# A change to a kernel

A Trainium2 kernel in raw Bass. Each change is traced through the code before it is run; then its result is given, and at the end why.

## The inputs

From the reference program:

~~~python
kernel_name = 'mk_seq_preln_d2_jaxref_r8_5f078e'
~~~

The reference program's inputs, by name, type and shape:

~~~text
L0_attn_x: float32 [4, 1024, 128]
L0_attn_Wq: float32 [1024, 128]
L0_attn_Wk: float32 [1024, 128]
L0_attn_Wv: float32 [1024, 128]
L0_attn_Wo: float32 [128, 1024]
L0_ffn_gate_w: float32 [8, 128]
L0_ffn_gate_b: float32 [8]
L0_ffn_expert_bias: float32 [8]
L0_ffn_w1: float32 [8, 128, 512]
L0_ffn_b1: float32 [8, 512]
L0_ffn_w2: float32 [8, 512, 128]
L0_ffn_b2: float32 [8, 128]
L1_attn_wq: float32 [128, 128]
L1_attn_w_down: float32 [128, 64]
L1_attn_wk_up: float32 [64, 128]
L1_attn_wv_up: float32 [64, 128]
L1_attn_wo: float32 [128, 128]
L1_ffn_gate_w: float32 [8, 128]
L1_ffn_w1: float32 [8, 128, 352]
L1_ffn_w2: float32 [8, 352, 128]
L1_ffn_w3: float32 [8, 128, 352]
L1_ffn_sw1: float32 [128, 192]
L1_ffn_sw2: float32 [192, 128]
L1_ffn_sw3: float32 [128, 192]
~~~

## The kernel

This version passes the check below. Parts that the changes do not touch are left out, as marked.

~~~python
from contextlib import ExitStack
import concourse.bass as bass
from concourse import mybir
ACT = mybir.ActivationFunctionType
ALU = mybir.AluOpType
AX_X = mybir.AxisListType.X
F32 = mybir.dt.float32
F32R = mybir.dt.float32r
BF16 = mybir.dt.bfloat16
I32 = mybir.dt.int32
U32 = mybir.dt.uint32
P = 128
D = 128
BATCH, SEQ = 4, 1024
TILES = SEQ // P
TOKENS = BATCH * SEQ
ALL_TILES = TOKENS // P
HALF = 512
LN_EPS = 1e-5
def ge(eng, sem, value):
    if isinstance(value, int) and value <= 0:
        return
    eng.wait_ge(sem, value)
def of(dram, index):
    if isinstance(index, int):
        return dram[index]
    names = "abcde"[:len(dram.shape) - 1]
    rest = " ".join(names[1:])
    return dram[bass.ds(index, 1)].rearrange(f"z {' '.join(names)} -> (z {names[0]}) {rest}")
class Kit:
    def __init__(self, nc, ctx, passed):
        self.nc, self.ctx, self.passed = nc, ctx, passed
    def scope(self, ctx):
        return Kit(self.nc, ctx, self.passed)
    def sb(self, name, shape, dt=F32):
        return self.ctx.enter_context(self.nc.sbuf_tensor(name, shape, dt))
    def ps(self, name, shape, dt=F32):
        return self.ctx.enter_context(self.nc.psum_tensor(name, shape, dt))
    def ge_apart(self, eng, sem, value):
# ... lines 40 to 176 stand in the diff
        for j in range(TILES):
            lead = max(0, j * P - half * HALF)
            if lead >= HALF:
                continue
            chunks.append((half, j, HALF - lead, at))
            at += 2 * (HALF - lead)
    return chunks, at
CHUNKS, P_COLS = chunk_plan()
# ... lines 185 to 191 stand in the diff
    DH = P // 2
    SEQ_BITS = PAIRS.bit_length() - 1
    with ExitStack() as ctx:
        k = kit.scope(ctx)
        xt = k.sb("a0_xt", [P, SEQ])
        xh = k.sb("a0_xh", [P, 2 * SEQ], F32R)
        xl = k.sb("a0_xl", [P, 2 * SEQ], F32R)
# ... lines 199 to 203 left out
        stage = k.sb("a0_stage", [P, 2, 2, SEQ], F32R)
        q_st = [k.sb(f"a0_q{i}", [P, 2, SEQ], F32R) for i in range(2)]
        kh_st = [k.sb(f"a0_kh{i}", [P, 2, SEQ], F32R) for i in range(2)]
        kl_st = [k.sb(f"a0_kl{i}", [P, 2, SEQ], F32R) for i in range(2)]
# ... lines 208 to 213 stand in the diff
        ot = k.sb("a0_ot", [P, SEQ])
# ... lines 215 to 220 stand in the diff
        wv_loaded = [sem(f"a0_wv_loaded{i}") for i in range(2)]
        wo_loaded = [sem(f"a0_wo_loaded{i}") for i in range(2)]
        w_high, w_split = sem("a0_w_high"), sem("a0_w_split")
        NAMES = ["k0", "k1", "q0", "q1", "v0", "v1"]
        proj = {n: sem(f"a0_proj_{n}") for n in NAMES}
        evac = {n: sem(f"a0_evac_{n}") for n in NAMES}
        high = {n: sem(f"a0_high_{n}") for n in NAMES[:4]}
        stacked = sem("a0_stacked")
        scored, tanh_done, exp_done, masked = (sem(f"a0_{n}") for n in ("scored", "tanh", "exp", "masked"))
        pv_done = [sem(f"a0_pv{i}") for i in range(2)]
        added = sem("a0_added")
        summed, recip, r_high, r_split = (sem(f"a0_{n}") for n in ("summed", "recip", "r_high", "r_split"))
# ... lines 233 to 241 left out
        xflat = x[:].rearrange("p t d -> p (t d)")
        def exists(u):
            return not isinstance(u, int) or 0 <= u < UNITS
        def chunk_of(buffer, i, cols=None):
            _, _, width, at = CHUNKS[i]
            a, b = cols or (0, width)
            return buffer[:, at:at + 2 * width].rearrange("p (h q) -> p h q", h=2)[:, :, a:b]
        def load_unit(sp, n, p):
            if not exists(n):
                return
            kit.ge_apart(sp, w_split, n - 1)
            sp.dma_start(w[p][:], of(w_dram, n & (PAIRS - 1))[:, 0:2, :]).then_inc(w_loaded[p], 16)
# ... lines 254 to 259 stand in the diff
            src = of(xt_dram, ((n >> SEQ_BITS) + 1) & (BATCH - 1))
            to = ((n + TILES) & (2 * TILES - 1)) * P
            for part_, x_ in ((1, xh), (2, xl)):
                sp.dma_start(x_[:, bass.ds(to, P)].bitcast(F32), src[part_][:, bass.ds(tile * P, P)])\
                    .then_inc(x_loaded, 16)
# ... lines 265 to 274 stand in the diff
                sp.dma_start(wo[p][:], of(w_dram, u & (PAIRS - 1))[:, 3, :]).then_inc(wo_loaded[p], 16)
            n, pn = u + 1, 1 - p
            if exists(n):
                kit.ge_apart(sp, proj["v1"], n - 1)
                sp.dma_start(wv[pn][:], of(w_dram, n & (PAIRS - 1))[:, 2, :]).then_inc(wv_loaded[pn], 16)
                sg = stage[:].bitcast(F32)
                A, B = slice(0, DH), slice(DH, P)
                for what, first, second in (("k", "k0", "k1"), ("q", "q0", "q1")):
                    kit.ge_apart(sp, evac[first], n + 1)
                    kit.ge_apart(sp, evac[second], n + 1)
                    if what == "q":
# ... lines 286 to 292 left out
                    for st, to, h, frm, hl in moves:
                        sp.dma_start(st[to, h, :].bitcast(F32), sg[frm, row, hl, :]).then_inc(stacked, 16)
            load_xt(sp, u + 1)
        def split_w(pool, n, p):
# ... lines 297 to 302 left out
            nc.gpsimd.tensor_tensor(wl[p][:], w[p][:, 0:2, :], wh[p][:].bitcast(F32),
                                    ALU.subtract).then_inc(w_split, 1)
        def pool_step(pool, u, p):
            for g in DIAGONAL_GROUPS:
                if exists(u):
                    kit.ge_apart(pool, exp_done, u * len(GROUPS) + g + 1)
                    for i in range(*GROUPS[g]):
                        blk = chunk_of(prob[p], i, (0, P))
                        last = nc.gpsimd.affine_select(out=blk, in_=blk, compare_op=ALU.is_ge, fill=0.0, base=0,
                                                       pattern=[[0, 2], [1, P]], channel_multiplier=-1)
                    last.then_inc(masked, 1)
                if g == 0:
                    split_w(pool, u + 2, p)
        def act_high(act, n, name):
# ... lines 317 to 322 left out
            nc.scalar.copy(stage[:, which, 0, half * HALF:(half + 1) * HALF], misc[:, half, :])\
                .then_inc(high[name], 1)
        def act_v(act, u, p, half):
# ... lines 326 to 328 left out
            nc.scalar.copy(v[p][:, half * (TILES // 2):(half + 1) * (TILES // 2), :].rearrange("p t d -> p (t d)"),
                           misc[:, half, :]).then_inc(evac[f"v{half}"], 1)
        def act_out(act, m, half):
            if not exists(m):
                return
            act.wait_ge(pv_done[half], m + 1)
            ge(act, wo_done[half], m)
# ... lines 336 to 341 stand in the diff
            g = 0
            for i in range(0, NCH, 2):
                both = (i, i + 1)
                for c in both:
                    if exists(u):
                        width = CHUNKS[c][2]
                        act.wait_ge(scored, u * NCH + c + 1)
                        nc.scalar.activation(chunk_of(prob[p], c), score_ps[:, c % 2, :, 0:width], ACT.Tanh,
                                             scale=scale / clamp).then_inc(tanh_done, 1)
# ... lines 351 to 357 left out
                if i + 2 == GROUPS[g][1]:
                    if exists(u):
                        a, (_, _, width, at) = CHUNKS[GROUPS[g][0]][3], CHUNKS[i + 1]
                        act.wait_ge(tanh_done, u * NCH + i + 2)
                        nc.scalar.activation(prob[p][:, a:at + 2 * width], prob[p][:, a:at + 2 * width], ACT.Exp,
                                             scale=clamp).then_inc(exp_done, 1)
                    g += 1
        def pe_scores(pe, u, p, i):
# ... lines 366 to 370 left out
            for h in range(2):
                for st in (kh_st, kl_st):
                    last = nc.tensor.matmul(score_ps[:, i % 2, h, 0:width], st[p][:, h, j * P:(j + 1) * P],
                                            q_st[p][:, h, q0:q0 + width], start=st is kh_st, stop=st is kl_st)
            last.then_inc(scored, 1)
        def pe_pv(pe, m, p, i):
            half, j, width, _ = CHUNKS[i]
            g = [g for g, (a, b) in enumerate(GROUPS) if a == i]
            if g and g[0] in DIAGONAL_GROUPS:
                pe.wait_ge(masked, m * 2 + DIAGONAL_GROUPS.index(g[0]) + 1)
            elif g:
                pe.wait_ge(exp_done, m * len(GROUPS) + g[0] + 1)
# ... lines 383 to 388 stand in the diff
                                      v[p][:, j, h * DH:(h + 1) * DH], chunk_of(prob[p], i)[:, h, :],
                                      start=j == 0, stop=j == last_j)
            if j == last_j:
                mm.then_inc(pv_done[half], 1)
        def pe_qk(pe, n, p, name):
# ... lines 394 to 399 stand in the diff
               {"q0": n + 1, "q1": n + 1, "k1": n - 2}.get(name, 0))
            cols = bass.ds(((n >> SEQ_BITS) & 1) * SEQ + half * HALF, HALF)
            terms = [(wh, xh), (wh, xl), (wl, xh)]
            for t, (ws, xs) in enumerate(terms):
# ... lines 404 to 406 left out
        def pe_v(pe, n, p, half):
            if exists(n + 1):
                pe.wait_ge(evac[f"q{half}"], n + 2)
# ... lines 410 to 416 stand in the diff
                mm = nc.tensor.matmul(misc[:, half, t * P:(t + 1) * P], xt[:, tile * P:(tile + 1) * P],
                                      wv[p][:], start=True, stop=True)
            mm.then_inc(proj[f"v{half}"], 1)
        def pe_sum(pe, m):
# ... lines 421 to 425 left out
            for half in range(2):
                for h in range(2):
                    row = 32 * (2 * half + h)
                    mm = nc.tensor.matmul(misc[row:row + 32, 0, :], ones[:, 0:32],
# ... lines 430 to 452 left out
        def pe_step(pe, u, p):
# ... lines 454 to 475 left out
        def dve_split(dve, n, name):
            which, half = "qk".index(name[0]), int(name[1])
            cols = slice(half * HALF, (half + 1) * HALF)
            dve.wait_ge(high[name], n + 1)
            nc.vector.tensor_tensor(stage[:, which, 1, cols], misc[:, half, :],
                                    stage[:, which, 0, cols].bitcast(F32), ALU.subtract).then_inc(evac[name], 1)
        def dve_adds(dve, m, p, g):
# ... lines 483 to 498 left out
            done = {0: 0, 1: 4, 2: 5, 3: 7}[g]
            for s, (kind, cols, a, b) in enumerate(steps):
                if kind == "acc":
                    dve.wait_ge(added, m * ADDS + done + s)
# ... lines 503 to 507 left out
        def dve_recip(dve, m):
            dve.wait_ge(summed, m + 1)
            ge(dve, bcast[1], m)
            nc.vector.reciprocal(rsum[:], misc[:, 0, :]).then_inc(recip, 1)
# ... lines 512 to 524 left out
        def dve_x_add(dve, m, half):
            dve.wait_ge(wo_done[half], m + 1)
            ge(dve, x_added[half], m)
            at = ((m >> SEQ_BITS) & (BATCH - 1)) * SEQ + half * HALF
            rows = xflat[:, bass.ds(at, HALF)]
            nc.vector.tensor_tensor(rows, rows, misc[:, half, :], ALU.add).then_inc(x_added[half], 1)
        def dve_step(dve, u, p):
# ... lines 532 to 536 left out
            for what, m, arg in order:
                if not exists(m):
                    continue
                if what == "norm":
                    dve_norm(dve, m, arg)
                elif what == "split":
                    dve_split(dve, m, arg)
                elif what == "x":
                    dve_x_add(dve, m, arg)
                elif what == "adds":
                    dve_adds(dve, m, p if m is u else 1 - p, arg)
                elif what == "recip":
                    dve_recip(dve, m)
                elif what == "r_high":
# ... lines 551 to 558 stand in the diff
                for par in range(2):
                    step(eng, it * 2 + (4 + par), par)
            for u in range(4 + 2 * looped, UNITS + 2):
                step(eng, u, u % 2)
# ... lines 563 to 585 stand in the diff
                    for h in range(2):
# ... lines 587 to 593 stand in the diff
QUADS = HEADS1 // QUAD
PARTS = 3
V_COLS, OUT_ROWS = 16, 32
class Projected:
    BUFS = 3
    ROWS = PARTS * PARTS * DH1
    def __init__(self, nc, kit):
        self.nc, self.kit = nc, kit
        self.part = [[kit.sb(f"p1_part{i}{par}", [P, PARTS, SEQ], BF16) for par in range(2)] for i in range(2)]
        self.values = [kit.sb(f"p1_values{par}", [P, QUADS, TILES, QUAD, V_COLS]) for par in range(2)]
        self.q_st = [kit.sb(f"a1_q{i}", [P, QUAD, SEQ], BF16) for i in range(self.BUFS)]
        self.k_st = [kit.sb(f"a1_k{i}", [P, QUAD, SEQ], BF16) for i in range(self.BUFS)]
        self.v_st = [kit.sb(f"a1_v{i}", [P, TILES, QUAD, V_COLS]) for i in range(self.BUFS)]
        self.identb = kit.sb("a1_identb", [P, P], BF16)
        self.page_mask = kit.sb("a1_page_mask", [P, P], BF16)
        self.ones_rows = kit.sb("a1_ones_rows", [PARTS, QUAD, SEQ], BF16)
        self.stored = [nc.alloc_semaphore(name=f"p1_stored{b}") for b in range(BATCH)]
        self.st_loaded = [nc.alloc_semaphore(name=f"a1_st_loaded{i}") for i in range(self.BUFS)]
# ... lines 612 to 615 left out
    def load_rows(self, sp, parts_dram, v_dram, n, b3):
        batch, quad = (n >> 2) & (BATCH - 1), n & (QUADS - 1)
        src = of(parts_dram, batch)
        for which, st in ((0, self.q_st), (1, self.k_st)):
            for a in range(PARTS):
                row0 = a * (PARTS * DH1)
                for b in range(PARTS):
                    part = a if which == 0 else b
                    rows = src[which * PARTS + part].rearrange("(g h d) t -> g d h t", g=QUADS, h=QUAD)
                    sp.dma_start(st[b3][row0 + b * DH1:row0 + (b + 1) * DH1, :, :], of(rows, quad))\
                        .then_inc(self.st_loaded[b3], 16)
        sp.dma_start(self.v_st[b3][:], of(of(v_dram, batch), quad)).then_inc(self.st_loaded[b3], 16)
def norm_project1(nc, kit, sem, x, ident, eps, wq_dram, wdown_dram, wk_dram, wv_dram, rope_dram, parts_dram, v_dram, kept):
    with ExitStack() as ctx:
        k = kit.scope(ctx)
        L = wdown_dram.shape[1]
# ... lines 632 to 636 left out
        stats = [k.sb(f"p1_stats{i}", [P, TILES, 6]) for i in range(2)]
        mv = [k.sb(f"p1_mv{i}", [P, TILES, 2]) for i in range(2)]
        std = [k.sb(f"p1_std{i}", [P, TILES]) for i in range(2)]
        rstd = [k.sb(f"p1_rstd{i}", [P, TILES]) for i in range(2)]
        xn = [k.sb(f"p1_xn{i}", [P, TILES, D]) for i in range(2)]
        xt = [k.sb(f"p1_xt{i}", [P, SEQ]) for i in range(2)]
# ... lines 643 to 645 left out
        turned = k.ps("p1_turned", [P, SEQ])
# ... lines 647 to 649 left out
        part, values = kept.part, kept.values
        rest = [k.sb(f"p1_rest{i}", [P, SEQ]) for i in range(2)]
        w_loaded, rope_loaded, v_set, masks_made = (sem(f"p1_{n}") for n in ("w_loaded", "rope_loaded", "v_set", "masks_made"))
        cleared, ones_made, ones_loaded = (sem(f"p1_{n}") for n in ("cleared", "ones_made", "ones_loaded"))
        stats_done, mv_done, std_done, rstd_done, xn_done = (sem(f"p1_{n}") for n in ("stats", "mv", "std", "rstd", "xn"))
        turn_done, xt_done, lat_done, lat_out, v_done, v_out = \
            (sem(f"p1_{n}") for n in ("turn", "xt", "lat", "lat_out", "v", "v_out"))
        projected, cos_done, sin_done, rot_done = (sem(f"p1_{n}") for n in ("projected", "cos", "sin", "rot"))
        hi_done, rest_done, mid_done, lo_done = (sem(f"p1_{n}") for n in ("hi", "rest", "mid", "lo"))
# ... lines 659 to 661 left out
        with nc.Block() as block:
            @block.sync
            def _(sp):
                for dst, frm in ((wd[:, 0, :], wdown_dram), (wd[:, 1, :], wdown_dram), (wq[:], wq_dram),
                                 (wk[0:L, :], wk_dram[:, 0, :]), (wk[L:P, :], wk_dram[:, 1, :]),
                                 (wv[0:L, :], wv_dram), (wv[L:P, :], wv_dram)):
                    sp.dma_start(dst, frm).then_inc(w_loaded, 16)
# ... lines 669 to 856 left out
def attention1(nc, kit, sem, ident, parts_dram, v_dram, kept, out, scale):
# ... lines 858 to 861 left out
    RING = 6
# ... lines 863 to 873 left out
        prob = [k.sb(f"a1_p{i}", [P, 2, HALF]) for i in range(RING)]
# ... lines 875 to 878 left out
        ot = k.sb("a1_ot", [P, 2, HALF])
        rs = k.sb("a1_rs", [P, TILES // 2, QUAD])
        score_ps = k.ps("a1_score", [P, 2, 2, HALF])
        out_ps = k.ps("a1_out", [P, HALF])
# ... lines 883 to 925 left out
        def load_unit(sp, n, b3, d3):
            if not exists(n):
                return
            kit.ge_apart(sp, pv_chunks, (n - BUFS + 1) * NCH)
            kept.load_rows(sp, parts_dram, v_dram, n, b3)
# ... lines 931 to 1095 left out
        def steps(eng, step):
            def plain(u):
                step(eng, u, u % BUFS, lambda k: (u + k) // BUFS)
            for u in (-1, 0):
                plain(u)
            looped = (UNITS - BUFS) // BUFS
            with eng.Fori(0, looped) as it:
                for i in range(BUFS):
                    step(eng, it * BUFS + (1 + i), (1 + i) % BUFS, lambda k, i=i: it + (1 + i + k) // BUFS)
            for u in range(1 + looped * BUFS, UNITS + 1):
                plain(u)
        with nc.Block() as block:
            @block.sync
            def _(sp):
                for b in range(1, BATCH):
                    sp.wait_ge(kept.stored[b], 16 * kept.STORES)
                steps(sp, sp_step)
            @block.gpsimd
            def _(pool):
                steps(pool, pool_step)
            @block.scalar
            def _(act):
                steps(act, act_step)
            @block.tensor
            def _(pe):
                steps(pe, pe_step)
            @block.vector
            def _(dve):
                nc.vector.memset(out_ps[:], 0.0).then_inc(out_cleared, 1)
                dve.sem_inc(rs_done, 1)
                steps(dve, dve_step)
# ... lines 1127 to 1131 left out
    def __init__(self, nc, kit, sem, tag, x, xt_all, w1_dram, w3_dram, w2_dram):
        self.nc = nc
        self.ROWS, self.NC = w2_dram.shape[:2]
        FF = w1_dram.shape[1]
        self.x, self.xt_all = x, xt_all
        self.w1, self.w3 = kit.sb(f"{tag}_w1", [P, FF]), kit.sb(f"{tag}_w3", [P, FF])
        self.w2 = kit.sb(f"{tag}_w2", [self.ROWS, self.NC, D])
        self.loads = [(self.w1, w1_dram), (self.w3, w3_dram), (self.w2, w2_dram)]
        self.silu = [kit.sb(f"{tag}_silu{i}", [self.ROWS, self.NC, HALF]) for i in range(2)]
        self.ht = [kit.sb(f"{tag}_ht{i}", [self.ROWS, self.NC, HALF]) for i in range(2)]
        self.h_ps = kit.ps(f"{tag}_h", [P, self.NC, HALF])
        self.g_ps = kit.ps(f"{tag}_g", [P, self.NC, HALF])
        self.y_ps = kit.ps(f"{tag}_y", [P, HALF])
        self.loaded = sem(f"{tag}_loaded")
        self.h_done, self.ht_done, self.silu_done, self.y_done, self.added = \
            (sem(f"{tag}_{n}") for n in ("h", "ht", "silu", "y", "added"))
# ... lines 1148 to 1181 left out
        rows = self.x[:].rearrange("p t d -> p (t d)")[:, n * HALF:(n + 1) * HALF]
        self.nc.vector.tensor_tensor(rows, rows, self.y_ps[:], ALU.add).then_inc(self.added, 1)
def dispatch(nc, kit, sem, tag, x, ident, eps, gate_dram, bias_dram, starts_dram, numbers_dram, choices, x_rows, w_loads,
             weights, tile_expert, tile_source, xt_all, shared, heads, wo_dram):
    E = gate_dram.shape[1]
# ... lines 1187 to 1196 left out
        bias = k.sb(f"{tag}_bias", [P, max(biases, 1), E])
# ... lines 1198 to 1200 left out
        stats = [k.sb(f"{tag}_stats{i}", [P, TILES, 6]) for i in range(2)]
        mv = [k.sb(f"{tag}_mv{i}", [P, TILES, 2]) for i in range(2)]
        std = [k.sb(f"{tag}_std{i}", [P, TILES]) for i in range(2)]
        rstd = [k.sb(f"{tag}_rstd{i}", [P, TILES]) for i in range(2)]
        xn = [[k.sb(f"{tag}_xn{c}{i}", [P, TILES, D + 1]) for i in range(2)] for c in range(choices)]
        xt = xt_all if xt_all is not None else k.sb(f"{tag}_xt", [P, TOKENS])
        logits = k.sb(f"{tag}_logits", [P, ALL_TILES, E])
        top = [k.sb(f"{tag}_top{c}", [P, ALL_TILES]) for c in range(choices)]
        shape = [P, TILES, E]
        at_max, left = k.sb(f"{tag}_at_max", shape), k.sb(f"{tag}_left", shape)
        first = k.sb(f"{tag}_first", [P, TILES])
# ... lines 1212 to 1214 left out
        base = [k.sb(f"{tag}_base{i}", [P, 1, E]) for i in range(BATCH + 1)]
# ... lines 1216 to 1229 left out
        turned = k.ps(f"{tag}_turned", [P, HALF])
        gate_ps = k.ps(f"{tag}_gate_ps", [P, HALF // E, E])[:, 0:TILES, :]
        rank_ps = k.ps(f"{tag}_rank_ps", [P, HALF // E, E])[:, 0:COLS + 1, :]
        loaded, numbers_loaded, starts_loaded, w_loaded = \
            (sem(f"{tag}_{n}") for n in ("loaded", "numbers_loaded", "starts_loaded", "w_loaded"))
        made, blank_made, cleared = (sem(f"{tag}_{n}") for n in ("made", "blank_made", "cleared"))
        stats_done, mv_done, std_done, rstd_done, xn_done, numbered, doubled = \
            (sem(f"{tag}_{n}") for n in ("stats", "mv", "std", "rstd", "xn", "numbered", "doubled"))
        turn_done, xt_done, gated, chosen, ranked = (sem(f"{tag}_{n}") for n in ("turn", "xt", "gated", "chosen", "ranked"))
        logits_read, placed, counted, tails_done = (sem(f"{tag}_{n}") for n in ("logits_read", "placed", "counted", "tails"))
        scattered = [sem(f"{tag}_scattered{b}") for b in range(BATCH)]
        step, exp_in, exp_done = (sem(f"{tag}_{n}") for n in ("step", "exp_in", "exp"))
# ... lines 1242 to 1261 left out
            def _(sp):
                if heads is not None:
                    sp.dma_start(wo[:], wo_dram).then_inc(wo_loaded, 16)
                sp.dma_start(gate[:], gate_dram).then_inc(loaded, 16)
                if biases:
                    sp.dma_start(bias[:], bias_dram).then_inc(loaded, 16)
                sp.dma_start(numbers[:], numbers_dram).then_inc(numbers_loaded, 16)
                sp.dma_start(starts[:], starts_dram).then_inc(starts_loaded, 16)
                if shared is not None:
                    for to, frm in shared.loads:
                        sp.dma_start(to[:], frm).then_inc(shared.loaded, 16)
                for to, frm in w_loads:
                    sp.dma_start(to[:], frm).then_inc(w_loaded, 16)
                sp.wait_ge(blank_made, 2)
                sp.dma_start(x_rows[E * REGION:E * REGION + SPARE].rearrange("n p d -> p n d"), blank[:, E:, :])\
                    .then_inc(cleared, 16)
                sp.wait_ge(tails_done, 1)
                for e in range(E):
                    tail = sp.value_load(tails[0:1, e:e + 1], min_val=0, max_val=E * REGION * P - P)
                    sp.dma_start(x_flat[bass.ds(tail, P), :], blank[:, e, :]).then_inc(cleared, 16)
                sp.wait_ge(cleared, 16 * (E + 1))
                sp.wait_ge(w_loaded, 16 * len(w_loads))
# ... lines 1284 to 1560 left out
def expert_tiles(nc, kit, sem, tag, ident, N, tile_expert, tile_source, wa_all, wb_all, NC, gated, biased, x_rows, y_entries):
    E, A = wa_all.shape[1:]
# ... lines 1563 to 1566 left out
    XS, AHEAD = 4, 3
# ... lines 1568 to 1577 left out
        turned = [k.ps(f"{tag}_turned{i}", [P, HALF]) for i in range(2)]
# ... lines 1579 to 1581 left out
        x_loaded = [sem(f"{tag}_x_loaded{i}") for i in range(XS)]
        stored = [sem(f"{tag}_stored{i}") for i in range(XS)]
        entry_done = sem(f"{tag}_entry")
        turn_done, xst_done, wa_done, wb_done, h_done, silu_done, ht_done, y_done, y_out = \
            (sem(f"{tag}_{n}") for n in ("turn", "xst", "wa", "wb", "h", "silu", "ht", "y", "y_out"))
# ... lines 1587 to 1693 left out
        def steps(eng, step):
            for u in range(-1, START):
                step(eng, u, u % XS)
            looped = (N - AHEAD - START) // XS
            with eng.Fori(0, looped) as it:
                for i in range(XS):
                    step(eng, it * XS + (START + i), (START + i) % XS)
            for u in range(START + XS * looped, N + 1):
                step(eng, u, u % XS)
        with nc.Block() as block:
            @block.sync
            def _(sp):
                for n in range(AHEAD - 1):
                    load(sp, n, n)
                steps(sp, sp_step)
            @block.gpsimd
            def _(pool):
                steps(pool, pool_step)
                for r in range(XS):
                    pool.wait_ge(stored[r], 16 * ((N + XS - 1 - r) // XS))
            @block.tensor
            def _(pe):
                steps(pe, pe_step)
            @block.scalar
            def _(act):
                steps(act, act_step)
            @block.vector
            def _(dve):
                steps(dve, dve_step)
def add_entries(nc, kit, sem, tag, x, weights, entries_dram, choices, out):
    RING = 4
    with ExitStack() as ctx:
# ... lines 1726 to 1728 left out
        added, stored = sem(f"{tag}_added"), sem(f"{tag}_stored")
        per_part = 1 if weights is None else 2
        parts = [(b, c) for b in range(BATCH) for c in range(choices)]
        with nc.Block() as block:
            @block.sync
            def _(sp):
                for n, (b, c) in enumerate(parts):
                    ge(sp, added, (n - RING + 1) * per_part)
                    first = (c * ALL_TILES + b * TILES) * P
                    sp.dma_start(got[:, n % RING, :, :],
                                 entries_dram[first:first + SEQ, :].rearrange("(t p) d -> p t d", p=P))\
                        .then_inc(arrived[n % RING], 16)
            @block.scalar
            def _(act):
                if out is not None:
                    for b in range(BATCH):
                        act.wait_ge(added, (b + 1) * choices * per_part)
                        act.dma_start(out[b].rearrange("(t p) d -> p t d", p=P), x[:, b * TILES:(b + 1) * TILES, :])\
                            .then_inc(stored, 16)
                    act.wait_ge(stored, 16 * BATCH)
            @block.vector
            def _(dve):
                for n, (b, c) in enumerate(parts):
                    dve.wait_ge(arrived[n % RING], 16 * (n // RING + 1))
                    part = got[:, n % RING, :, :]
                    if weights is not None:
                        first = c * ALL_TILES + b * TILES
                        nc.vector.tensor_tensor(part, part, weights[:, first:first + TILES].unsqueeze(2)
                                                .to_broadcast([P, TILES, D]), ALU.mult).then_inc(added, 1)
                        dve.wait_ge(added, n * per_part + 1)
                    to = x[:, b * TILES:(b + 1) * TILES, :]
                    nc.vector.tensor_tensor(to, to, part, ALU.add).then_inc(added, 1)
def tiles_of_rows(choices, experts):
    return choices * ALL_TILES + experts - 1
def ffn(nc, kit, sem, n, choices, x, ident, eps, gate_dram, bias_dram, starts_dram, numbers_dram, wa_dram, wb_dram, NC,
        shared_w, heads, wo_dram, out):
    E = gate_dram.shape[1]
# ... lines 1766 to 1769 left out
    with ExitStack() as ctx:
# ... lines 1771 to 1777 left out
        with ExitStack() as gate_ctx:
# ... lines 1779 to 1781 left out
            dispatch(nc, g, sem, f"d{n}", x, ident, eps, gate_dram, bias_dram, starts_dram, numbers_dram, choices, x_rows,
                     [(wa_all, wa_dram), (wb_all, wb_dram)], weights, tile_expert, tile_source, xt_all, shared, heads, wo_dram)
        expert_tiles(nc, k, sem, f"e{n}", ident, N, tile_expert, tile_source, wa_all, wb_all, NC, gated, not gated, x_rows,
                     y_entries)
        add_entries(nc, k, sem, f"add{n}", x, weights, y_entries, choices, out)
def transformer_kernel(nc, x_in, l0_attn_w, gate0, gate0_bias, starts0, numbers0, wa_0, wb_0,
                       wq, w_down, wk_up, wv_up, wo, rope, gate1, starts1, numbers1,
                       wa_1, wb_1, sw1, sw3, sw2, out):
    DH0, CLAMP = 64, 50.0
    with ExitStack() as ctx:
        kit = Kit(nc, ctx, ctx.enter_context(nc.semaphore("passed")))
        def in_stage(stage, *args):
            taken = []
            def sem(name):
                taken.append(nc.alloc_semaphore(name=name))
                return taken[-1]
            stage(nc, kit, sem, *args)
            nc.clear_and_free_semaphores(taken)
            nc.all_engine_barrier()
        x = kit.sb("x", [P, ALL_TILES, D])
        ident = kit.sb("ident", [P, P])
        ones = kit.sb("ones", [P, 32])
        eps = kit.sb("eps", [P, 1])
# ... lines 1805 to 1813 stand in the diff
            with ExitStack() as kept_ctx:
                kept = Projected(nc, kit.scope(kept_ctx))
                in_stage(norm_project1, x, ident, eps, wq, w_down, wk_up, wv_up, rope, parts, values, kept)
                in_stage(attention1, ident, parts, values, kept, heads, DH1 ** -0.5)
                nc.clear_and_free_semaphores(kept.all_semaphores())
                nc.all_engine_barrier()
            in_stage(ffn, 1, 2, x, ident, eps, gate1, None, starts1, numbers1, wa_1, wb_1, 3, (sw1, sw3, sw2), heads, wo, out)
# ... lines 1821 to 1831 left out
def kernel(L0_attn_x, L0_attn_Wq, L0_attn_Wk, L0_attn_Wv, L0_attn_Wo, L0_ffn_gate_w, L0_ffn_gate_b,
# ... lines 1833 to 1851 left out
    def numbers(choices, experts):
        tiles = np.concatenate([np.arange(ALL_TILES), choices * ALL_TILES + np.arange(tiles_of_rows(choices, experts))])
# ... lines 1854 to 1886 left out
    for name, array in laid_out.items():
        array = np.ascontiguousarray(array)
        arrays[f"in_{name}"] = array
        args.append(nc.dram_tensor(f"in_{name}", array.shape, mybir.dt.from_np(array.dtype), kind="ExternalInput").ap())
# ... lines 1891 to 1894 left out
~~~

## The check

Each version is built for the chip and then run in the instruction-level simulator with its race detector on. The run must end, and the outputs must be finite and agree with the reference within bounds. A version can fail by a data race, a semaphore race, a deadlock, NaN or inf, wrong values, a read of memory that it has not written, or a refusal by the build. The simulator fills memory that was never written with NaN and refuses most reads of bytes that still belong to an earlier tile.

## Change 1, to the kernel above

~~~diff
--- before.py
+++ after.py
@@ -40,137 +40,6 @@
         ge(eng, sem, value)
         if not isinstance(value, int):
             eng.sem_inc(self.passed, 1)
-def load_residual(nc, kit, sem, x_dram, x, ident, ones, eps):
-    loaded, made = sem("x_loaded"), sem("consts_made")
-    with nc.Block() as block:
-        @block.sync
-        def _(sp):
-            for b in range(BATCH):
-                sp.dma_start(x[:, b * TILES:(b + 1) * TILES, :],
-                             x_dram[b].rearrange("(t p) d -> p t d", p=P)).then_inc(loaded, 16)
-            sp.wait_ge(loaded, 16 * BATCH)
-        @block.gpsimd
-        def _(pool):
-            nc.gpsimd.memset(ident[:], 0.0).then_inc(made, 1)
-            nc.gpsimd.memset(ones[:], 1.0).then_inc(made, 1)
-            nc.gpsimd.memset(eps[:], LN_EPS).then_inc(made, 1)
-            kit.ge_apart(pool, made, 3)
-            nc.gpsimd.affine_select(out=ident[:], in_=ident[:], compare_op=ALU.not_equal, fill=1.0, base=0,
-                                    pattern=[[1, P]], channel_multiplier=-1).then_inc(made, 1)
-            kit.ge_apart(pool, made, 4)
-class Norm:
-    def __init__(self, nc, kit, sem, tag, x):
-        self.nc, self.kit = nc, kit
-        self.xflat = x[:].rearrange("p t d -> p (t d)")
-        self.stats = kit.sb(f"{tag}_stats", [P, TILES, 6])
-        self.mv = kit.sb(f"{tag}_mv", [P, TILES, 2])
-        self.mv_all = kit.sb(f"{tag}_mv_all", [P, ALL_TILES, 2])
-        self.std = kit.sb(f"{tag}_std", [P, ALL_TILES])
-        self.rstd = kit.sb(f"{tag}_rstd", [P, ALL_TILES])
-        self.centred = kit.sb(f"{tag}_centred", [P, TILES, D])
-        self.xn = [kit.sb(f"{tag}_xn{i}", [P, TILES, D]) for i in range(2)]
-        self.stats_done, self.mv_done, self.kept = (sem(f"{tag}_{n}") for n in ("stats", "mv", "mv_kept"))
-        self.std_done, self.rstd_done = sem(f"{tag}_std"), sem(f"{tag}_rstd")
-        self.centred_done, self.xn_done = sem(f"{tag}_centred"), sem(f"{tag}_xn")
-    def dve_statistics(self, dve):
-        nc = self.nc
-        mv_flat = self.mv_all[:].rearrange("p t c -> p (t c)")
-        with dve.Fori(0, BATCH) as b:
-            for t in range(TILES):
-                last = nc.vector.bn_stats(self.stats[:, t, :], self.xflat[:, bass.ds(b * SEQ + t * D, D)])
-            last.then_inc(self.stats_done, 1)
-            self.kit.ge_apart(dve, self.stats_done, b + 1)
-            for t in range(TILES):
-                last = nc.vector.bn_aggr(self.mv[:, t, :], self.stats[:, t, :])
-            last.then_inc(self.mv_done, 1)
-            dve.wait_ge(self.mv_done, b + 1)
-            nc.vector.tensor_copy(mv_flat[:, bass.ds(b * (2 * TILES), 2 * TILES)],
-                                  self.mv[:].rearrange("p t c -> p (t c)")).then_inc(self.kept, 1)
-            dve.wait_ge(self.kept, b + 1)
-        dve.wait_ge(self.std_done, 1)
-        nc.vector.reciprocal(self.rstd[:], self.std[:]).then_inc(self.rstd_done, 1)
-        dve.wait_ge(self.rstd_done, 1)
-    def act_std(self, act, eps):
-        act.wait_ge(self.kept, BATCH)
-        self.nc.scalar.activation(self.std[:], self.mv_all[:, :, 1], ACT.Sqrt, bias=eps[:, 0:1])\
-            .then_inc(self.std_done, 1)
-    def dve_xn(self, dve, b, p):
-        nc = self.nc
-        shape = [P, TILES, D]
-        rows = self.xflat[:, bass.ds(b * SEQ, SEQ)].rearrange("p (t d) -> p t d", d=D)
-        mean = self.mv_all[:].rearrange("p t c -> p (t c)")[:, bass.ds(b * (2 * TILES), 2 * TILES)]\
-            .rearrange("p (t c) -> p t c", c=2)[:, :, 0:1]
-        nc.vector.tensor_tensor(self.centred[:], rows, mean.to_broadcast(shape), ALU.subtract)\
-            .then_inc(self.centred_done, 1)
-        dve.wait_ge(self.centred_done, b + 1)
-        nc.vector.tensor_tensor(self.xn[p][:], self.centred[:],
-                                self.rstd[:, bass.ds(b * TILES, TILES)].unsqueeze(2).to_broadcast(shape), ALU.mult)\
-            .then_inc(self.xn_done, 1)
-        dve.wait_ge(self.xn_done, b + 1)
-def layernorm(nc, kit, sem, tag, x, ident, eps, xt_dram):
-    with ExitStack() as ctx:
-        k = kit.scope(ctx)
-        norm = Norm(nc, k, sem, tag, x)
-        xt = [k.sb(f"{tag}_xt{i}", [P, SEQ]) for i in range(2)]
-        high = [k.sb(f"{tag}_high{i}", [P, SEQ], F32R) for i in range(2)]
-        low = [k.sb(f"{tag}_low{i}", [P, SEQ], F32R) for i in range(2)]
-        turned = [k.ps(f"{tag}_turned{i}", [P, SEQ]) for i in range(2)]
-        turn_done, xt_done, high_done, low_done = (sem(f"{tag}_{n}") for n in ("turn", "xt", "high", "low"))
-        stored = [sem(f"{tag}_stored{i}") for i in range(2)]
-        def in_pairs(eng, step):
-            with eng.Fori(0, BATCH // 2) as it:
-                for p in range(2):
-                    step(it, it * 2 + p, p)
-        with nc.Block() as block:
-            @block.vector
-            def _(dve):
-                dve.sem_inc(turn_done, 2)
-                norm.dve_statistics(dve)
-                def low_part(it, b, p):
-                    dve.wait_ge(high_done, b + 3)
-                    dve.wait_ge(stored[p], it * 48 + 48)
-                    nc.vector.tensor_tensor(low[p][:], xt[p][:], high[p][:].bitcast(F32), ALU.subtract)\
-                        .then_inc(low_done, 1)
-                with dve.Fori(0, BATCH // 2) as it:
-                    for p in range(2):
-                        dve.wait_ge(turn_done, it * 2 + p + 1)
-                        norm.dve_xn(dve, it * 2 + p, p)
-                    for p in range(2):
-                        low_part(it, it * 2 + p, p)
-            @block.scalar
-            def _(act):
-                norm.act_std(act, eps)
-                def step(it, b, p):
-                    act.wait_ge(turn_done, b + 3)
-                    act.wait_ge(stored[p], it * 48 + 48)
-                    nc.scalar.copy(xt[p][:], turned[p][:]).then_inc(xt_done, 1)
-                    nc.scalar.copy(high[p][:], turned[p][:]).then_inc(high_done, 1)
-                in_pairs(act, step)
-            @block.tensor
-            def _(pe):
-                pe.sem_inc(high_done, 2)
-                def step(it, b, p):
-                    pe.wait_ge(norm.xn_done, b + 1)
-                    pe.wait_ge(high_done, b + 1)
-                    for t in range(TILES):
-                        last = nc.tensor.transpose(turned[p][:, t * P:(t + 1) * P], norm.xn[p][:, t, :], ident[:])
-                    last.then_inc(turn_done, 1)
-                in_pairs(pe, step)
-            @block.sync
-            def _(sp):
-                for p in range(2):
-                    sp.sem_inc(stored[p], 48)
-                def step(it, b, p):
-                    out = of(xt_dram, b)
-                    sp.wait_ge(xt_done, b + 1)
-                    sp.dma_start(out[0], xt[p][:]).then_inc(stored[p], 16)
-                    sp.wait_ge(high_done, b + 3)
-                    sp.dma_start(out[1], high[p][:].bitcast(F32)).then_inc(stored[p], 16)
-                    sp.wait_ge(low_done, b + 1)
-                    sp.dma_start(out[2], low[p][:].bitcast(F32)).then_inc(stored[p], 16)
-                in_pairs(sp, step)
-                for p in range(2):
-                    sp.wait_ge(stored[p], 48 * (1 + BATCH // 2))
 def chunk_plan():
     chunks, at = [], 0
     for half in range(2):
@@ -185,7 +54,7 @@
 NCH = len(CHUNKS)
 GROUPS = [(0, 4), (4, 6), (6, 8), (8, 12)]
 DIAGONAL_GROUPS = (0, 3)
-def attention0(nc, kit, sem, x, xt_dram, w_dram, ones, scale, clamp):
+def attention0(nc, kit, sem, x_dram, x, ident, ones, eps, xt_dram, w_dram, scale, clamp):
     PAIRS = w_dram.shape[0]
     UNITS = BATCH * PAIRS
     assert PAIRS == TILES
@@ -208,6 +77,7 @@
         v = [k.sb(f"a0_v{i}", [P, TILES, P]) for i in range(2)]
         prob = [k.sb(f"a0_p{i}", [P, P_COLS]) for i in range(2)]
         part = k.sb("a0_part", [P, 2, SEQ])
+        xn = [part[:, i, :].rearrange("p (t d) -> p t d", d=D) for i in range(2)]
         rsum = k.sb("a0_rsum", [P, HALF])
         rhl = k.sb("a0_rhl", [P, 2, HALF], F32R)
         spread = k.sb("a0_spread", [P, 2, P], F32R)
@@ -215,6 +85,18 @@
         score_ps = k.ps("a0_score", [P, 2, 2, HALF])
         out_ps = k.ps("a0_out", [P, 2, HALF])
         misc = k.ps("a0_misc", [P, 2, HALF])
+        assert P_COLS == 3 * (BATCH - 1) * SEQ
+        kept = [[prob[1][:, (3 * (b - 1) + what) * SEQ:(3 * (b - 1) + what + 1) * SEQ] for what in range(3)]
+                for b in range(1, BATCH)]
+        stats = ot[:, 0:6 * ALL_TILES].rearrange("p (t c) -> p t c", c=6)
+        mv = ot[:, 6 * ALL_TILES:8 * ALL_TILES].rearrange("p (t c) -> p t c", c=2)
+        std, rstd = ot[:, 8 * ALL_TILES:9 * ALL_TILES], ot[:, 9 * ALL_TILES:10 * ALL_TILES]
+        turned = out_ps[:].rearrange("p h c -> p (h c)")
+        in_loaded = [sem(f"a0_in_loaded{b}") for b in range(BATCH)]
+        made, stats_done, mv_done, std_done, rstd_done, xn_done = \
+            (sem(f"a0_{n}") for n in ("made", "stats", "mv", "std", "rstd", "xn"))
+        turn_done, xt_done, xh_done, xl_done = (sem(f"a0_{n}") for n in ("turn", "xt", "xh", "xl"))
+        xt_stored = [sem(f"a0_xt_stored{b}") for b in range(BATCH)]
         x_loaded = sem("a0_x_loaded")
         xt_loaded = sem("a0_xt_loaded")
         w_loaded = [sem(f"a0_w_loaded{i}") for i in range(2)]
@@ -254,6 +136,9 @@
         def load_x(sp, n):
             if not exists(n):
                 return
+            if isinstance(n, int) and n == 0:
+                for b in range(1, BATCH):
+                    sp.wait_ge(xt_stored[b], 48)
             kit.ge_apart(sp, proj["q1"], n)
             kit.ge_apart(sp, x_loaded, n * 32 + 32)
             tile = n & (TILES - 1)
@@ -265,10 +150,14 @@
         def load_xt(sp, n):
             if not exists(n):
                 return
+            if isinstance(n, int) and n == 0:
+                sp.wait_ge(xt_stored[0], 16)
+                return
             kit.ge_apart(sp, proj["v1"], n)
             sp.dma_start(xt[:], of(xt_dram, (n >> SEQ_BITS) & (BATCH - 1))[0]).then_inc(xt_loaded, 16)
         def sp_step(sp, u, p):
-            load_x(sp, u + 1)
+            if not (isinstance(u, int) and u == -1):
+                load_x(sp, u + 1)
             load_unit(sp, u + 2, p)
             if exists(u):
                 kit.ge_apart(sp, wo_done[1], u - 1)
@@ -336,6 +225,9 @@
             nc.scalar.copy(ot[:, half * HALF:(half + 1) * HALF], out_ps[:, half, :]).then_inc(out_evac[half], 1)
         def act_step(act, u, p):
             act_out(act, u - 2, 1)
+            if isinstance(u, int) and u == 1:
+                for b in range(1, BATCH):
+                    act.wait_ge(xt_stored[b], 48)
             if exists(u):
                 ge(act, pv_done[1], u - 1)
                 ge(act, added, (u - 1) * ADDS)
@@ -383,6 +275,9 @@
             if j == 0:
                 ge(pe, out_evac[half], m)
                 ge(pe, evac["v1"], m + 1)
+                if isinstance(m, int) and m == 0:
+                    pe.wait_ge(xt_done, BATCH)
+                    pe.wait_ge(xl_done, BATCH)
             last_j = max(c[1] for c in CHUNKS if c[0] == half)
             for h in range(2):
                 mm = nc.tensor.matmul(out_ps[h * DH:(h + 1) * DH, half, HALF - width:HALF],
@@ -394,6 +289,9 @@
             which, half = "qk".index(name[0]), int(name[1])
             if name == "k0":
                 pe.wait_ge(x_loaded, ((n >> SEQ_BITS) << (SEQ_BITS + 5)) + 32)
+                if isinstance(n, int) and n == 0:
+                    pe.wait_ge(xh_done, 1)
+                    pe.wait_ge(xl_done, 1)
                 pe.wait_ge(w_split, n + 1)
                 ge(pe, x_added[0], n - 2)
             ge(pe, {"q0": evac["k0"], "q1": evac["k1"], "k1": x_added[1]}.get(name, evac["k0"]),
@@ -410,7 +308,10 @@
             else:
                 ge(pe, x_added[half], n - 1)
             if half == 0:
-                pe.wait_ge(xt_loaded, n * 16 + 16)
+                if isinstance(n, int) and n == 0:
+                    pe.wait_ge(xt_done, 1)
+                else:
+                    pe.wait_ge(xt_loaded, n * 16)
                 pe.wait_ge(wv_loaded[p], 16 * (n >> 1) + 16)
             for t in range(TILES // 2):
                 tile = half * (TILES // 2) + t
@@ -551,8 +452,65 @@
                     dve_r_high(dve, m)
                 else:
                     dve_r_low(dve, m)
-        def steps(eng, step):
-            for u in range(-1, 4):
+        def sp_store(sp, b):
+            for what, done in ((0, xt_done), (1, xh_done), (2, xl_done)):
+                if b == 0 and what > 0:
+                    continue
+                sp.wait_ge(done, b + 1)
+                frm = xt[:] if b == 0 else kept[b - 1][what]
+                sp.dma_start(xt_dram[b, what], frm).then_inc(xt_stored[b], 16)
+        def act_deviation(act, b):
+            tiles = slice(b * TILES, (b + 1) * TILES)
+            if b == 0:
+                act.wait_ge(made, 4)
+            act.wait_ge(mv_done, (b + 1) * TILES)
+            nc.scalar.activation(std[:, tiles], mv[:, tiles, 1], ACT.Sqrt, bias=eps[:, 0:1]).then_inc(std_done, 1)
+        def act_turned(act, b):
+            act.wait_ge(turn_done, b + 1)
+            high = xh[:, 0:SEQ] if b == 0 else kept[b - 1][1].bitcast(F32R)
+            nc.scalar.copy(high, turned).then_inc(xh_done, 1)
+            if b == 0:
+                act.wait_ge(xl_done, 1)
+            nc.scalar.copy(xt[:] if b == 0 else kept[b - 1][0], turned).then_inc(xt_done, 1)
+        def pe_turn(pe, b):
+            if b == 0:
+                pe.wait_ge(made, 4)
+            pe.wait_ge(xn_done, (b + 1) * TILES)
+            ge(pe, xt_done, b)
+            if b == 1:
+                pe.wait_ge(xl_done, 1)
+            for t in range(TILES):
+                mm = nc.tensor.transpose(turned[:, t * P:(t + 1) * P], xn[b % 2][:, t, :], ident[:])
+            mm.then_inc(turn_done, 1)
+        def dve_statistics(dve, b):
+            dve.wait_ge(in_loaded[b], 16)
+            for t in range(b * TILES, (b + 1) * TILES):
+                nc.vector.bn_stats(stats[:, t, :], x[:, t, :]).then_inc(stats_done, 1)
+            for t in range(b * TILES, (b + 1) * TILES):
+                dve.wait_ge(stats_done, t + 1)
+                nc.vector.bn_aggr(mv[:, t, :], stats[:, t, :]).then_inc(mv_done, 1)
+        def dve_normed(dve, b):
+            tiles = slice(b * TILES, (b + 1) * TILES)
+            dve.wait_ge(std_done, b + 1)
+            nc.vector.reciprocal(rstd[:, tiles], std[:, tiles]).then_inc(rstd_done, 1)
+            dve.wait_ge(rstd_done, b + 1)
+            ge(dve, turn_done, b - 1)
+            for t in range(TILES):
+                at = b * TILES + t
+                nc.vector.tensor_scalar(xn[b % 2][:, t, :], x[:, at, :], mv[:, at, 0:1], rstd[:, at:at + 1],
+                                        ALU.subtract, ALU.mult).then_inc(xn_done, 1)
+        def dve_low(dve, b):
+            if b == 0:
+                dve.wait_ge(xh_done, 1)
+                nc.vector.tensor_tensor(xl[:, 0:SEQ], turned, xh[:, 0:SEQ].bitcast(F32), ALU.subtract).then_inc(xl_done, 1)
+            else:
+                dve.wait_ge(xt_done, b + 1)
+                nc.vector.tensor_tensor(kept[b - 1][2].bitcast(F32R), kept[b - 1][0], kept[b - 1][1], ALU.subtract)\
+                    .then_inc(xl_done, 1)
+        def steps(eng, step, after_first):
+            step(eng, -1, 1)
+            after_first()
+            for u in range(0, 4):
                 step(eng, u, u % 2)
             looped = (UNITS - 5) // 2
             with eng.Fori(0, looped) as it:
@@ -563,23 +521,59 @@
         with nc.Block() as block:
             @block.sync
             def _(sp):
-                for part_, x_ in ((1, xh), (2, xl)):
-                    sp.dma_start(x_[:, 0:SEQ].bitcast(F32), xt_dram[0, part_]).then_inc(x_loaded, 16)
-                load_unit(sp, 0, 0)
-                steps(sp, sp_step)
+                for b in range(BATCH):
+                    sp.dma_start(x[:, b * TILES:(b + 1) * TILES, :],
+                                 x_dram[b].rearrange("(t p) d -> p t d", p=P)).then_inc(in_loaded[b], 16)
+                    if b == 0:
+                        load_unit(sp, 0, 0)
+                sp.sem_inc(x_loaded, 32)
+                def rest():
+                    for b in range(1, BATCH):
+                        sp_store(sp, b)
+                    load_x(sp, 0)
+                sp_store(sp, 0)
+                steps(sp, sp_step, rest)
                 sp.wait_ge(x_loaded, 32 * (UNITS + 1))
             @block.gpsimd
             def _(pool):
+                nc.gpsimd.memset(ident[:], 0.0).then_inc(made, 1)
+                nc.gpsimd.memset(ones[:], 1.0).then_inc(made, 1)
+                nc.gpsimd.memset(eps[:], LN_EPS).then_inc(made, 1)
+                pool.wait_ge(made, 3)
+                nc.gpsimd.affine_select(out=ident[:], in_=ident[:], compare_op=ALU.not_equal, fill=1.0, base=0,
+                                        pattern=[[1, P]], channel_multiplier=-1).then_inc(made, 1)
                 split_w(pool, 0, 0)
-                steps(pool, pool_step)
+                steps(pool, pool_step, lambda: None)
             @block.scalar
             def _(act):
-                steps(act, act_step)
+                def rest():
+                    for b in range(1, BATCH):
+                        act_deviation(act, b)
+                        act_turned(act, b)
+                act_deviation(act, 0)
+                act_turned(act, 0)
+                steps(act, act_step, rest)
             @block.tensor
             def _(pe):
-                steps(pe, pe_step)
+                def rest():
+                    for b in range(1, BATCH):
+                        pe_turn(pe, b)
+                pe_turn(pe, 0)
+                steps(pe, pe_step, rest)
             @block.vector
             def _(dve):
+                def rest():
+                    dve_normed(dve, 1)
+                    for b in range(2, BATCH):
+                        dve_statistics(dve, b)
+                        dve_low(dve, b - 1)
+                        dve_normed(dve, b)
+                    dve_low(dve, BATCH - 1)
+                    dve.wait_ge(turn_done, BATCH)
+                dve_statistics(dve, 0)
+                dve_normed(dve, 0)
+                dve_low(dve, 0)
+                dve_statistics(dve, 1)
                 nc.vector.memset(spread[:].bitcast(F32), 0.0).then_inc(spread_made, 1)
                 dve.wait_ge(spread_made, 1)
                 for half in range(2):
@@ -587,7 +581,7 @@
                         row = 32 * (2 * half + h)
                         nc.vector.memset(spread[row:row + 1, half, h * DH:(h + 1) * DH].bitcast(F32), 1.0)\
                             .then_inc(spread_made, 1)
-                steps(dve, dve_step)
+                steps(dve, dve_step, rest)
 PAGE = 32
 HEADS1, DH1 = 16, 8
 QUAD = 4
@@ -1805,9 +1799,7 @@
         xt0 = nc.dram_tensor("xt0", [BATCH, 3, P, SEQ], F32).ap()
         parts = nc.dram_tensor("qk_parts", [BATCH, 2 * PARTS, P, SEQ], BF16).ap()
         values = nc.dram_tensor("values", [BATCH, QUADS, P, TILES, QUAD, V_COLS], F32).ap()
-        in_stage(load_residual, x_in, x, ident, ones, eps)
-        in_stage(layernorm, "ln0", x, ident, eps, xt0)
-        in_stage(attention0, x, xt0, l0_attn_w, ones, DH0 ** -0.5, CLAMP)
+        in_stage(attention0, x_in, x, ident, ones, eps, xt0, l0_attn_w, DH0 ** -0.5, CLAMP)
         in_stage(ffn, 0, 1, x, ident, eps, gate0, gate0_bias, starts0, numbers0, wa_0, wb_0, 4, None, None, None, None)
         with ExitStack() as heads_ctx:
             heads = kit.scope(heads_ctx).sb("heads", [P, ALL_TILES, D])
~~~

### Trace

1. Hunks in order.
- `load_residual`, `Norm` and `layernorm` are removed, with their semaphores and buffers.
- The `attention0` signature gains `x_dram`, `ident` and `eps`.
- `xn` views alias `part`; `kept` aliases `prob[1]`; `stats`, `mv`, `std` and `rstd` alias `ot`; `turned` aliases `out_ps`. New semaphores are added.
- `load_x` and `load_xt` get special cases at n = 0; `sp_step` skips `load_x` at u = -1.
- `act_step` waits for `xt_stored` at u = 1; `pe_pv`, `pe_qk` and `pe_v` get waits at unit 0, and the `xt_loaded` count shifts to `n * 16`.
- New helpers `sp_store` to `dve_low` appear; `steps` takes `after_first`; the blocks are rewired; the call site loses two stages.

2. Does `kept` fit in `prob[1]`? Half 0 has widths 512+384+256+128 = 1280. Half 1 has 5·512+384+256+128 = 3328. Doubled, the sum is 9216, and 3·3·1024 = 9216, so the assert holds. NCH is 12. `ot` holds 10·32 = 320 of 1024 columns. `turned` is 1024 fp32 over two banks, and each 128-column transpose stays within one bank.

3. Do constants arrive first? Pool runs three memsets, waits `made` 3, then `affine_select` makes 4. ACT at b = 0 and PE at b = 0 wait 4, which covers `eps`, `ident` and `ones`. Later stages follow the barrier in `in_stage`.

4. Batch 0 prologue. SP loads x per batch on separate `in_loaded[b]`. DVE waits 16, does 8 `bn_stats`, and each `bn_aggr` waits `stats_done` t+1. ACT waits `mv_done` 8, then writes `std`. DVE waits `std_done` 1, runs the reciprocal, waits `rstd_done` 1, then runs eight `tensor_scalar` instructions. The two [P,1] scalars are both fp32, which the Trainium skill's VectorE page requires to match. PE waits `xn_done` 8 and transposes.

5. Do ACT and DVE collide in the `turned` banks? ACT copies `xh`; DVE waits `xh_done` 1 and reads `turned`; ACT waits `xl_done` 1 before copying `xt`. `pe_turn(1)` waits `xt_done` 1 and `xl_done` 1. For b = 2 and 3 only ACT reads `turned`, and `ge(pe, xt_done, b)` holds the next transposes. The DVE subtract of b >= 1 reads SBUF only. The order in these lines excludes the collision described by the skill's PSUM page.

6. Can `rest` deadlock? DVE `normed(1)` needs `std_done` 2; ACT needs `mv_done` 16, supplied by `dve_statistics(dve, 1)` before step -1. `dve_low(1)` needs `xt_done` 2, which needs `turn_done` 2, then `xn_done` 16, already issued. `normed(2)` needs `std_done` 3, from `mv_done` 24, issued before `dve_low(1)`. The b = 3 trip repeats this. SP step -1 waits for unit 0 evacuations, which need nothing from `rest`. `pe_v` for unit 0 needs `evac` q at 2, so it belongs after step -1. The body of `pe_step` is left out; no printed wait forms a cycle.

7. Are the aliased buffers released? `normed(2)` overwrites `xn[0]` after `turn_done` 1, `normed(3)` overwrites `xn[1]` after 2, and DVE waits `turn_done` 4 before its later steps use `part`. `act_out(0)` overwrites `ot` after `pv_done`; PE's first PV waits `xl_done` 4, which follows the last DVE reads of `mv` and `rstd`. `prob[1]` is first rewritten at u = 1, after ACT waits `xt_stored[b]` 48 for b = 1..3; each of those sums three DMAs.

8. Do the counts agree? `x_loaded` starts with `sem_inc` 32; `load_x(0)` waits 32, and unit 8 on PE waits (1<<8)+32 = 288 = 32+8·32. `load_xt(0)` issues no DMA, so unit n waits 16n; unit 1 waits 16. `load_xt(1)` may overwrite `xt`, because SP waited `xt_stored[0]` 16 and also waits `proj["v1"]` 1. The end wait 32·33 = 1056 equals 32 plus 32 calls of `load_x`. Thus `load_x` really runs for every n from 0 to 31.

9. Who writes the DRAM bytes that those 32 calls read? The source is `of(xt_dram, ((n >> SEQ_BITS) + 1) & (BATCH - 1))`, parts 1 and 2. PAIRS = TILES = 8, so SEQ_BITS = 3. For n = 0..7 this is batch 1, for 8..15 batch 2, for 16..23 batch 3; all are stored and waited for before `load_x(0)`. For n = 24..31 it is (3+1)&3 = 0.

10. Is `xt_dram[0, 1]` or `[0, 2]` ever written? The only printed store is `sp_store`, and it holds `if b == 0 and what > 0:` followed by `continue`. Only `xt_dram[0, 0]` is written. The removed `layernorm` stored `out[1]` and `out[2]` for every b, including 0. `xt0` is an internal DRAM tensor made for this purpose. At n = 24, tile 0, two DMAs read columns 0..127 of both unwritten parts, and n = 31 reads columns 896..1023. These reads happen on every schedule.

11. Are the loaded values consumed? For n = 24 the target is ((24+8)&15)·128 = 0, so slot 0 fills by n = 31. Units 24..31 use slot (3 & 1) = 1, and no unit 32 exists. No printed matmul reads the bad columns, so outputs would stay finite. The fault is therefore the read itself: `xh` and `xl` receive bytes that the check fills with NaN. If a DMA's source is not examined, the run could still end correctly.

12. Remaining places. `load_xt` for n = 1..31 reads part 0 of batches 0..3, all written. The destination `bitcast(F32R)` on `kept` keeps four bytes per element, and `xl` takes one PSUM input only. `sp_store` reads `xt` after `xt_done` 1.

13. Weighing: ordering, counts and aliases close. One certain defect remains, the wrap-around `load_x` for n = 24..31 reading `xt0` parts 1 and 2 of batch 0, which nothing writes any more. The forecast is a failure by a read of never-written memory. The main doubt is that the copied bytes are dead, so a check that looks only at consuming instructions would let the version pass.

Verdict before the run: it reads memory that it has not written, or goes out of bounds (chance of passing: 38 in 100).

### Result

The version produced NaN or inf.

~~~text
NonfiniteError: xt0 has 16384 nan elements, 100%
~~~

## Trying a fix

Steps 9 and 10 found it: `xt0` is `xt_dram`, and 16384 is the 128 by 128 tile that `load_x` reads at n = 24. Storing parts 1 and 2 of batch 0 again supplies the bytes; `load_xt` must then wait for 48, before slot 0 is reloaded.

~~~diff
--- before.py
+++ after.py
@@ -152,5 +152,5 @@
                 return
             if isinstance(n, int) and n == 0:
-                sp.wait_ge(xt_stored[0], 16)
+                sp.wait_ge(xt_stored[0], 48)
                 return
             kit.ge_apart(sp, proj["v1"], n)
@@ -455,8 +455,7 @@
         def sp_store(sp, b):
             for what, done in ((0, xt_done), (1, xh_done), (2, xl_done)):
-                if b == 0 and what > 0:
-                    continue
                 sp.wait_ge(done, b + 1)
-                frm = xt[:] if b == 0 else kept[b - 1][what]
+                first = (xt[:], xh[:, 0:SEQ].bitcast(F32), xl[:, 0:SEQ].bitcast(F32))
+                frm = first[what] if b == 0 else kept[b - 1][what]
                 sp.dma_start(xt_dram[b, what], frm).then_inc(xt_stored[b], 16)
         def act_deviation(act, b):
~~~

All twelve parts of `xt_dram` are now stored before `load_x` starts. The new stores wait for `xh_done` 1 and `xl_done` 1, which need no progress of SP beyond the input loads. The wait for 48 ends them before `load_x` at n = 8 overwrites slot 0. The final `x_loaded` count stays 1056. The remaining risk is a later fault that the stop at n = 24 hid, which looks small. Chance of passing: 90 in 100.

The patched version passed the check.

The run confirms that storing parts 1 and 2 of batch 0 clears the fault; the patched version was not run on a chip. The message gives no index, so n = 24 is inferred. A wait for 16 left in `load_xt` would not do: three DMAs now raise `xt_stored[0]`, and nothing orders the later two after that wait or after the first DMA's completion. The wait for 48 could also stand in the loop of `load_x` at n = 0, if the wait in `load_xt` were then dropped. The patch gives up two saved stores, and SP starts its `rest` only after all three stores of batch 0 have landed.

## Why change 1 failed

The rule is the check's NaN fill, applied to a DMA source: the copy itself is refused, whether or not a later instruction uses the bytes. Before the change, `layernorm` stored `out[1]` and `out[2]` for every batch, which covered the wrap-around.

By the printed lines only the checker objects. A chip would copy stale bytes that no matmul uses (not run). The repair defines those bytes, which stay unused.

The trace in hindsight. The forecast of a failure was right and named the right fault, though the check reported it as NaN or inf and not as a read of unwritten memory. Steps 9 and 10 decided it. Step 11's open doubt, "If a DMA's source is not examined", is settled: the message reports the source tensor itself. Its finding that no printed matmul reads those columns stands, which makes this a complaint about dead data. Step 6 rested in part on the left-out body of `pe_step`. The trace named no second fault, and the patched version met none.

To carry over. When a change drops stores to a DRAM scratch tensor because the first batch stays on chip, run every prefetch index to its last trip: a masked wrap-around can still read the dropped slice, even if its data is never used.
